# A change to a kernel

A Trainium2 kernel in raw Bass. Each change is traced through the code before it is run; then its result is given, and at the end why.

## The inputs

From the reference program:

~~~python
kernel_name = 'mk_prb_d1_jaxref_r4_488456'
_drawn_inputs = setup_inputs
def setup_inputs(seed: int=0):
    np.random.seed(seed)
    _w = jnp.asarray
    def _L0_attn_setup():
        import jax, jax.numpy as jnp
        import numpy as np
        B, L, D = (4, 1024, 256)
        LN_EPS = 1e-05
        SCAN_EPS = 1e-08
        key = jax.random.key(seed)
        ks = jax.random.split(key, 5)
        s = 1.0 / np.sqrt(D)
        return {'X': jax.random.normal(ks[0], (B, L, D), dtype=jnp.float32), 'Wa': jax.random.normal(ks[1], (D, D), dtype=jnp.float32) * s, 'ba': jnp.zeros((D,), dtype=jnp.float32), 'Wb': jax.random.normal(ks[2], (D, D), dtype=jnp.float32) * s, 'bb': jnp.zeros((D,), dtype=jnp.float32), 'Wc': jax.random.normal(ks[3], (D, D), dtype=jnp.float32) * s, 'bc': jnp.zeros((D,), dtype=jnp.float32), 'gamma': jnp.ones((D,), dtype=jnp.float32), 'beta': jnp.zeros((D,), dtype=jnp.float32), 'h0': jax.random.normal(ks[4], (1, D), dtype=jnp.float32)}
    _L0_attn_in = _L0_attn_setup()
    def _L0_ffn_setup():
        import jax, jax.numpy as jnp
        import numpy as np
        EMB = 256
        FF = 4 * EMB
        def _ternary(w):
            scale = jnp.maximum(jnp.mean(jnp.abs(w)), 1e-08)
            w_t = jnp.clip(jnp.round(w / scale), -1.0, 1.0)
            return w + jax.lax.stop_gradient(w_t - w)
        key = jax.random.key(seed)
        kx, k1, k2, kb1, kb2 = jax.random.split(key, 5)
        x = jax.random.normal(kx, (4, 512, EMB), dtype=jnp.float32)
        lim1 = 1.0 / np.sqrt(EMB)
        lim2 = 1.0 / np.sqrt(FF)
        W1 = jax.random.uniform(k1, (FF, EMB), jnp.float32, -lim1, lim1)
        b1 = jax.random.uniform(kb1, (FF,), jnp.float32, -lim1, lim1)
        W2 = jax.random.uniform(k2, (EMB, FF), jnp.float32, -lim2, lim2)
        b2 = jax.random.uniform(kb2, (EMB,), jnp.float32, -lim2, lim2)
        return {'x': x, 'W1': W1, 'b1': b1, 'W2': W2, 'b2': b2}
    _L0_ffn_in = _L0_ffn_setup()
    _d = {'L0_attn_X': _L0_attn_in['X'], 'L0_attn_Wa': _L0_attn_in['Wa'], 'L0_attn_ba': _L0_attn_in['ba'], 'L0_attn_Wb': _L0_attn_in['Wb'], 'L0_attn_bb': _L0_attn_in['bb'], 'L0_attn_Wc': _L0_attn_in['Wc'], 'L0_attn_bc': _L0_attn_in['bc'], 'L0_attn_gamma': _L0_attn_in['gamma'], 'L0_attn_beta': _L0_attn_in['beta'], 'L0_attn_h0': _L0_attn_in['h0'], 'L0_ffn_W1': _L0_ffn_in['W1'], 'L0_ffn_b1': _L0_ffn_in['b1'], 'L0_ffn_W2': _L0_ffn_in['W2'], 'L0_ffn_b2': _L0_ffn_in['b2']}
    _x0 = _d['L0_attn_X']
    _d['L0_attn_X'] = jax.random.normal(jax.random.fold_in(jax.random.key(seed), 1), (4, 1024, 256), dtype=_x0.dtype)
    del _x0
    return _d
def setup_inputs(seed=0):
    import zlib
    import numpy as np
    out = dict(_drawn_inputs(seed))
    spreads = {'L0_attn_ba': (0.0, 0.8),
     'L0_attn_bb': (0.0, 2.0),
     'L0_attn_bc': (0.0, 2.0),
     'L0_attn_gamma': (1.0, 0.6),
     'L0_attn_beta': (0.0, 0.8)}
    factors = {'L0_attn_Wa': 8.0,
     'L0_attn_Wb': 8.0,
     'L0_attn_Wc': 8.0,
     'L0_attn_h0': 39.373,
     'L0_ffn_b1': 24.272,
     'L0_ffn_b2': 64.0}
    for name, (base, spread) in spreads.items():
        noise = np.random.default_rng([zlib.crc32(name.encode()), seed]).standard_normal(out[name].shape)
        drawn = base * np.exp(spread * noise) if base else spread * noise
        out[name] = jnp.asarray(drawn.astype(out[name].dtype))
    for name, factor in factors.items():
        out[name] = (out[name] * factor).astype(out[name].dtype)
    return out
~~~

## The kernel

This version passes the check below. Parts that the changes do not touch are left out, as marked.

~~~python
from contextlib import ExitStack
import concourse.bass as bass
from concourse import mybir
P = 128
ALU = mybir.AluOpType
ACT = mybir.ActivationFunctionType
F32 = mybir.dt.float32
F16 = mybir.dt.float16
LN_EPS = 1e-5
SCAN_EPS = 1e-8
TERNARY_EPS = 1e-8
ROW_SCALE = 2.0**10
WEIGHT_SCALE = 2.0**6
PROJ_SCALE = ROW_SCALE * WEIGHT_SCALE
G_BUFFERS = 4
ZN_POOL = 4
PIECES = 4
def build(nc, X, Wa, ba, Wb, bb, Wc, bc, gamma, beta, h0, W1, b1, W2, b2, out):
    TILES, L, D = X.shape
    FF = W1.shape[0]
    SUBS = L // P
    KB = D // P
    FB = FF // P
    HALF = L // 2
    NPROJ = 3 * KB
    BN = 6
    assert L == 1024 and KB == 2 and FB == 8 and TILES >= 3
    PROJ_BIAS, STATE0, B2, B1 = 0, NPROJ, NPROJ + KB, NPROJ + 2 * KB
    NPAR = B1 + FB
    x_rows = X.rearrange("b (s p) d -> p b s d", p=P)
    out_rows = out.rearrange("b (s p) d -> p b s d", p=P)
    with ExitStack() as ctx:
        def sb(name, shape, dt=F32):
            return ctx.enter_context(nc.sbuf_tensor(name, shape, dt))
        def sem(name):
            return ctx.enter_context(nc.semaphore(name))
        slot = [ctx.enter_context(nc.psum_tensor(f"slot{i}", [P, L], F32)) for i in range(4)]
        rows = sb("rows", [P, TILES * SUBS * D])
        xn = sb("xn", [P, SUBS, D])
        zn = sb("zn", [P, SUBS, D])
        x_hi = sb("x_hi", [P, KB, L], F16)
        x_lo = sb("x_lo", [P, KB, L], F16)
        z_hi = sb("z_hi", [P, KB, L], F16)
        z_lo = sb("z_lo", [P, KB, L], F16)
        decay = sb("decay", [P, KB, L])
        inverse = sb("inverse", [P, KB, L])
        state = sb("state", [P, KB, L])
# ... lines 48 to 52 left out
        halves = sb("halves", [P, 4, SUBS])
# ... lines 54 to 56 left out
        scalars = sb("scalars", [P, 6, SUBS])
        var_eps, both_eps, rstd, rstd_both, std, rstd_n = (scalars[:, i, :] for i in range(6))
        minus_half = sb("minus_half", [P, SUBS])
        ident = sb("ident", [P, P])
        ident16 = sb("ident16", [P, P], F16)
        averager = sb("averager", [P, P])
        gamma_rows = sb("gamma_rows", [KB, P])
# ... lines 64 to 67 left out
        par = sb("par", [P, NPAR])
# ... lines 69 to 77 left out
        w1_below = g_lo[:, 2:4, :].rearrange("p a b -> p (a b)")
        w2_rows = state[:].rearrange("p a b -> p (a b)")
        w2_tern = sb("w2_tern", [P, FF * KB], F16)
        w2_held = sb("w2_held", [P, FF * KB])
        magnitudes = gelu[:, 0:2, :].rearrange("p a b -> p (a b)")
        abs_sums = sb("abs_sums", [P, 2])
        threshold = sb("threshold", [P, 2])
        minus_threshold = sb("minus_threshold", [P, 2])
        w1T = sb("w1T", [P, KB, FF], F16)
        w2T = sb("w2T", [P, FB, D], F16)
# ... lines 88 to 96 left out
        pool_consts = sem("pool_consts")
# ... lines 98 to 127 left out
        xn_done = sem("xn_done")
        zn_done = sem("zn_done")
        zn_pool_done = sem("zn_pool_done")
        residual_done = sem("residual_done")
        z_turned = sem("z_turned")
        x_turned = sem("x_turned")
        z_hi_done = sem("z_hi_done")
        z_lo_done = sem("z_lo_done")
        x_hi_done = sem("x_hi_done")
        x_lo_done = sem("x_lo_done")
        gate_summed = sem("gate_summed")
        gate_done = sem("gate_done")
        in_summed = sem("in_summed")
        read_summed = sem("read_summed")
# ... lines 142 to 144 left out
        term_done = sem("term_done")
        sum_done = sem("sum_done")
        state_done = sem("state_done")
        read_done = sem("read_done")
# ... lines 149 to 152 left out
        down_summed = sem("down_summed")
        last_summed = sem("last_summed")
        mixed_done = sem("mixed_done")
# ... lines 156 to 158 left out
        def tile_rows(t, first, n):
            return rows[:, bass.ds(t * (SUBS * D) + first * D, n * D)]
        @block.sync
        def _(sp):
            n = SUBS // PIECES
            for i in range(PIECES):
                sp.dma_start(tile_rows(0, i * n, n).rearrange("p (s d) -> p s d", d=D),
                             x_rows[:, 0, i * n:(i + 1) * n, :]).then_inc(piece_loaded[i], 16)
            for i, w in enumerate((Wa, Wb, Wc)):
                sp.dma_start(w_proj[:, i * KB:(i + 1) * KB, :],
                             w.rearrange("(k p) d -> p k d", p=P)).then_inc(proj_loaded, 16)
            sp.dma_start(w1_rows.rearrange("p (f d) -> p f d", d=D),
                         W1.rearrange("(f p) d -> p f d", p=P)).then_inc(w1_loaded, 16)
            sp.dma_start(w2_rows.rearrange("p (k f) -> p k f", f=FF),
                         W2.rearrange("(k p) f -> p k f", p=P)).then_inc(w2_loaded, 16)
            for at, v in ((PROJ_BIAS, ba), (PROJ_BIAS + KB, bb), (PROJ_BIAS + 2 * KB, bc),
                          (STATE0, h0.rearrange("a d -> (a d)")), (B2, b2), (B1, b1)):
                n = v.shape[0] // P
                sp.dma_start(par_rows[at:at + n, :], v.rearrange("(k p) -> k p", p=P)).then_inc(par_loaded, 16)
            sp.wait_ge(w2_loaded, 16)
            for t in range(1, TILES):
                if t > 1:
                    sp.wait_ge(x_loaded, 16 * (t - 1))
                sp.dma_start(tile_rows(t, 0, SUBS).rearrange("p (s d) -> p s d", d=D),
                             x_rows[:, t]).then_inc(x_loaded, 16)
            with sp.Fori(0, TILES) as t:
                for half in range(2):
                    sp.wait_ge(out_done, t * 2 + half + 1)
                    n = SUBS // 2
                    sp.dma_start(out_rows[:, bass.ds(t, 1), half * n:(half + 1) * n, :],
                                 tile_rows(t, half * n, n).rearrange("p (b s d) -> p b s d", b=1, d=D)
                                 ).then_inc(out_stored, 16)
            sp.wait_ge(out_stored, 16 * 2 * TILES)
        @block.gpsimd
        def _(pool):
            nc.gpsimd.memset(ident[:], 0.0).then_inc(ident_started, 1)
            pool.wait_ge(ident_started, 1)
            nc.gpsimd.affine_select(out=ident[:], in_=ident[:], compare_op=ALU.not_equal, fill=1.0,
                                    base=0, pattern=[[-1, P]], channel_multiplier=1).then_inc(ident_made, 1)
            nc.gpsimd.memset(minus_half[:], -0.5).then_inc(pool_consts, 1)
            nc.gpsimd.memset(averager[:], 1.0 / (FF * D)).then_inc(pool_consts, 1)
            nc.gpsimd.memset(zeros[:], 0.0).then_inc(pool_consts, 1)
            def norm_scalars(g, s0=0, s1=SUBS):
                n = 4 * g
                c = slice(s0, s1)
                pool.wait_ge(moments_done, 4 * g + 4)
                nc.gpsimd.tensor_tensor(rstd[:, c], var_eps[:, c], minus_half[:, c], ALU.pow).then_inc(scalars_done, 1)
                nc.gpsimd.tensor_tensor(rstd_both[:, c], both_eps[:, c], minus_half[:, c],
                                        ALU.pow).then_inc(scalars_done, 1)
                pool.wait_ge(scalars_done, n + 1)
                nc.gpsimd.tensor_tensor(std[:, c], var_eps[:, c], rstd[:, c], ALU.mult).then_inc(scalars_done, 1)
                pool.wait_ge(scalars_done, n + 3)
                nc.gpsimd.tensor_tensor(rstd_n[:, c], rstd_both[:, c], std[:, c], ALU.mult).then_inc(scalars_done, 1)
            def residuals(t):
                for half in range(2):
                    n = SUBS // 2
                    pool.wait_ge(xn_done, SUBS * t + n * (half + 1))
                    r = tile_rows(t, half * n, n)
                    nc.gpsimd.tensor_tensor(r, r, xn[:, half * n:(half + 1) * n, :].rearrange("p s d -> p (s d)"),
                                            ALU.add).then_inc(residual_done, 1)
            def tile(t, last):
                for f in range(FB):
                    if f == G_BUFFERS and not last:
                        norm_scalars(t + 2)
                    pool.wait_ge(g_hi_done, FB * t + f + 1)
                    nc.gpsimd.tensor_tensor(g_lo[:, f, :], gelu[:, f % G_BUFFERS, :], g_hi[:, f, :],
                                            ALU.subtract).then_inc(g_lo_done, 1)
                if not last:
                    residuals(t + 1)
            pool.wait_ge(pool_consts, 1)
            norm_scalars(0, 0, SUBS // 2)
            norm_scalars(1, SUBS // 2, SUBS)
            pool.wait_ge(scalars_done, 8)
            for s in range(SUBS - ZN_POOL, SUBS):
                pool.wait_ge(xn_done, s + 1)
                nc.gpsimd.tensor_scalar(zn[:, s, :], xn[:, s, :], rstd_n[:, s:s + 1], 1.0,
                                        ALU.mult, ALU.mult).then_inc(zn_pool_done, 1)
            residuals(0)
            pool.wait_ge(threshold_ready, 2)
            nc.gpsimd.tensor_scalar(w2_held[:], w2_rows, threshold[:, 1:2], minus_threshold[:, 1:2],
                                    ALU.min, ALU.max).then_inc(w2_held_done, 1)
            pool.wait_ge(w2_held_done, 1)
            nc.gpsimd.tensor_tensor(w2_held[:], w2_rows, w2_held[:], ALU.subtract).then_inc(w2_excess_done, 1)
            tile(0, False)
            with pool.Fori(1, TILES - 1) as t:
                tile(t, False)
            tile(TILES - 1, True)
        @block.scalar
        def _(act):
            act.dma_start(gamma_rows[:], gamma.rearrange("(k p) -> k p", p=P)).then_inc(gamma_loaded, 16)
            act.dma_start(beta_rows[:], beta.rearrange("(a d) -> a d", a=1).broadcast_to([P, D])
                          ).then_inc(beta_loaded, 16)
            act.wait_ge(ident_made, 1)
            nc.scalar.copy(ident16[:], ident[:]).then_inc(ident16_made, 1)
            def second_norm(g, t, subs=SUBS):
                act.wait_ge(scalars_done, 4 * g + 4)
                for s in range(subs):
                    act.wait_ge(xn_done, SUBS * t + s + 1)
                    nc.scalar.mul(zn[:, s, :], xn[:, s, :], rstd_n[:, s:s + 1]).then_inc(zn_done, 1)
            def high_part(t, k, turned, hi, done, at=2):
                act.wait_ge(turned, KB * t + k + 1)
                nc.scalar.activation(hi[:, k, :], slot[at + k][:], ACT.Copy, scale=ROW_SCALE).then_inc(done, 1)
            second_norm(0, 0, SUBS - ZN_POOL)
            act.wait_ge(par_scaled, 1)
            for k in range(KB):
                act.wait_ge(proj_turned, k + 1)
                nc.scalar.activation(w_hi[:, k, :], slot[k][:, 0:NPROJ * P], ACT.Copy,
                                     scale=gamma_scaled[:, k:k + 1]).then_inc(proj_hi, 1)
            def magnitude_sums(m, w, loaded):
                act.wait_ge(loaded, 16)
                if m:
                    act.wait_ge(abs_summed, m)
                nc.scalar.activation(magnitudes, w, ACT.Abs, accum_out=abs_sums[:, m:m + 1]).then_inc(abs_summed, 1)
            magnitude_sums(0, w1_rows, w1_loaded)
            for k in range(KB):
                high_part(0, k, x_turned, x_hi, x_hi_done)
            for k in range(KB):
                high_part(0, k, z_turned, z_hi, z_hi_done, at=0)
            magnitude_sums(1, w2_rows, w2_loaded)
            def tile(t, first, last):
                for e in range(KB):
                    if first and e == 1:
                        act.wait_ge(w1_turned, 1)
                        nc.scalar.copy(w1T[:, 0, :], slot[0][:, 0:HALF].bitcast(F16)).then_inc(w1_placed, 1)
                    act.wait_ge(gate_summed, KB * t + e + 1)
                    nc.scalar.activation(decay[:, e, :], slot[2 + e][:], ACT.Sigmoid, bias=bias_proj[:, e:e + 1],
                                         scale=1.0 / PROJ_SCALE).then_inc(gate_done, 1)
                def g_high(f):
                    act.wait_ge(gelu_done, FB * t + f + 1)
                    nc.scalar.copy(g_hi[:, f, :], gelu[:, f % G_BUFFERS, :]).then_inc(g_hi_done, 1)
                for f in range(FB):
                    act.wait_ge(up_summed, FB * t + f + 1)
                    if f >= G_BUFFERS:
                        act.wait_ge(g_lo_done, FB * t + f - G_BUFFERS + 1)
                    nc.scalar.activation(gelu[:, f % G_BUFFERS, :], slot[f % 4][:], ACT.Gelu,
                                         bias=par[:, B1 + f:B1 + f + 1], scale=1.0 / ROW_SCALE).then_inc(gelu_done, 1)
                    if f >= 1:
                        g_high(f - 1)
                g_high(FB - 1)
                if first:
                    act.wait_ge(w2_excess_done, 1)
                    nc.scalar.activation(w2_tern[:], w2_held[:], ACT.Sign).then_inc(w2_ternary_ready, 1)
                    act.wait_ge(w2_turned, 1)
                    nc.scalar.copy(w2T[:].rearrange("p a b -> p (a b)"), slot[1][:].bitcast(F16)
                                   ).then_inc(w2_placed, 1)
                if not last:
                    second_norm(t + 2, t + 1)
                    for k in range(KB):
                        high_part(t + 1, k, z_turned, z_hi, z_hi_done)
                    for k in range(KB):
                        high_part(t + 1, k, x_turned, x_hi, x_hi_done)
            act.wait_ge(bias_ready, 1)
            tile(0, True, False)
            with act.Fori(1, TILES - 1) as t:
                tile(t, False, False)
            tile(TILES - 1, False, True)
        @block.tensor
        def _(pe):
            def turn_norm(t, k, src, produced, turned, at=2):
                if produced is not None:
                    pe.wait_ge(*produced)
                for s in range(SUBS):
                    mm = nc.tensor.transpose(slot[at + k][:, s * P:(s + 1) * P], src[:, s, k * P:(k + 1) * P], ident[:])
                mm.then_inc(turned, 1)
            def project(dst, j, summed, low=None):
                passes = [(w, z, k) for w, z in ((w_hi, z_hi), (w_lo, z_hi), (w_hi, z_lo)) for k in range(KB)]
                for n, (w, z, k) in enumerate(passes):
                    if low is not None and n == 2 * KB:
                        pe.wait_ge(z_lo_done, low)
                    for half in range(2):
                        c = slice(half * HALF, (half + 1) * HALF)
                        mm = nc.tensor.matmul(dst[:, c], w[:, k, j * P:(j + 1) * P], z[:, k, c],
                                              start=(n == 0), stop=(n == len(passes) - 1))
                mm.then_inc(summed, 1)
            pe.wait_ge(ident_made, 1)
            pe.wait_ge(gamma_loaded, 16)
# ... lines 335 to 340 left out
            def average_magnitude(m, at):
                pe.wait_ge(abs_summed, m + 1)
                nc.tensor.matmul(slot[at][:, 0:1], averager[:], abs_sums[:, m:m + 1],
                                 start=True, stop=True).then_inc(mean_abs, 1)
# ... lines 345 to 353 left out
            def turn_w2():
                pe.wait_ge(w2_ternary_ready, 1)
                turned = slot[1][:].bitcast(F16)
                for f in range(FB):
                    for k in range(KB):
                        mm = nc.tensor.transpose(turned[:, f * D + k * P:f * D + (k + 1) * P],
                                                 w2_tern[:, k * FF + f * P:k * FF + (f + 1) * P], ident16[:])
                mm.then_inc(w2_turned, 1)
            pe.wait_ge(par_scaled, 1)
            turn_norm(0, 0, xn, (xn_done, SUBS), x_turned)
            turn_norm(0, 1, xn, None, x_turned)
            pe.wait_ge(proj_lo, 1)
            pe.wait_ge(zn_pool_done, ZN_POOL)
            turn_norm(0, 0, zn, (zn_done, SUBS - ZN_POOL), z_turned, at=0)
            pe.wait_ge(pool_consts, 2)
            pe.wait_ge(proj_lo, 2)
            average_magnitude(0, 1)
            pe.wait_ge(mean_floored, 1)
            turn_norm(0, 1, zn, None, z_turned, at=0)
            def turn_small():
                pe.wait_ge(z_lo_done, KB)
                pe.wait_ge(par_loaded, 16 * 6)
                nc.tensor.transpose(slot[1][:, HALF:HALF + NPAR], par_rows[:], ident[0:NPAR, 0:NPAR]
                                    ).then_inc(par_turned, 1)
                average_magnitude(1, 1)
            def turn_out(t, half, mixed, at=0):
                pe.wait_ge(mixed_done, mixed)
                for s in range(SUBS // 2):
                    for e in range(KB):
                        tok = (half * (SUBS // 2) + s) * P
                        mm = nc.tensor.transpose(slot[at + half][:, s * D + e * P:s * D + (e + 1) * P],
                                                 state[:, e, tok:tok + P], ident[:])
                mm.then_inc(out_turned, 1)
            def down(t, k, halves, summed):
                for f in range(FB):
                    pe.wait_ge(g_lo_done, FB * t + f + 1)
                    for g in (g_hi, g_lo):
                        for half in halves:
                            c = slice(half * HALF, (half + 1) * HALF)
                            mm = nc.tensor.matmul(slot[k][:, c], w2T[:, f, k * P:(k + 1) * P], g[:, f, c],
                                                  start=(f == 0 and g is g_hi), stop=(f == FB - 1 and g is g_lo))
                mm.then_inc(summed, 1)
            def tile(t, first, last):
                for e in range(KB):
                    pe.wait_ge(z_hi_done, KB * t + KB)
                    pe.wait_ge(x_lo_done, KB * t + e + 1)
                    project(slot[2 + e], e, gate_summed, low=KB * t + KB)
                    if first and e == 0:
                        turn_small()
                if first:
                    turn_w1()
                for f in range(FB):
                    if f < 2:
                        if first:
                            pe.wait_ge(w1_placed, 1)
                            pe.wait_ge(w1_rest_placed, 1)
                            pe.wait_ge(par_ready, 1)
                            pe.wait_ge(mean_floored, 2)
                        else:
                            pe.wait_ge(mixed_done, KB * t - KB + f + 1)
                    elif f < 4:
                        pe.wait_ge(gate_done, KB * t + f - 2 + 1)
                    else:
                        pe.wait_ge(gelu_done, FB * t + f - 4 + 1)
                    dst = slot[f % 4]
                    for k in range(KB):
                        for n, xs in enumerate((x_hi, x_lo)):
                            for half in range(2):
                                c = slice(half * HALF, (half + 1) * HALF)
                                mm = nc.tensor.matmul(dst[:, c], w1T[:, k, f * P:(f + 1) * P], xs[:, k, c],
                                                      start=(k == 0 and n == 0), stop=(k == KB - 1 and n == 1))
                    mm.then_inc(up_summed, 1)
                if not first:
                    for half in range(2):
                        pe.wait_ge(gelu_done, FB * t + 5 + half)
                        turn_out(t - 1, half, KB * t)
                pe.wait_ge(gelu_done, FB * t + 7)
                project(slot[2], KB, in_summed)
                pe.wait_ge(gelu_done, FB * t + 8)
                project(slot[3], 2 * KB, read_summed)
                if first:
                    turn_w2()
                else:
                    pe.wait_ge(out_done, 2 * t - 1)
                project(slot[0], KB + 1, in_summed)
                if first:
                    pe.wait_ge(w2_placed, 1)
                else:
                    pe.wait_ge(out_done, 2 * t)
                project(slot[1], 2 * KB + 1, read_summed)
                if not last:
                    pe.wait_ge(term_done, KB * t + 1)
                    turn_norm(t + 1, 0, zn, (zn_done, SUBS * (t + 2) - ZN_POOL), z_turned)
                    pe.wait_ge(read_done, KB * t + 1)
                    turn_norm(t + 1, 1, zn, None, z_turned)
                    pe.wait_ge(term_done, KB * t + 2)
                    down(t, 0, (0, 1), down_summed)
                    for k in range(KB):
                        pe.wait_ge(z_lo_done, KB * t + KB + k + 1)
                        turn_norm(t + 1, k, xn, None, x_turned)
                    pe.wait_ge(read_done, KB * t + 2)
                    down(t, 1, (0, 1), down_summed)
            tile(0, True, False)
            with pe.Fori(1, TILES - 1) as t:
                tile(t, False, False)
            t = TILES - 1
            tile(t, False, True)
            for half in range(2):
                for k in range(KB):
                    if half == 0:
                        pe.wait_ge((term_done, read_done)[k], KB * t + 2)
                    down(t, k, (half,), last_summed)
                    if half == 1 and k == 0:
                        turn_out(t, 0, KB * t + 2, at=2)
            turn_out(t, 1, KB * t + 4, at=2)
        @block.vector
        def _(dve):
# ... lines 471 to 474 left out
            ALL = slice(0, SUBS)
# ... lines 476 to 493 left out
            def variances_both_eps(g, c=ALL):
                dve.wait_ge(moments_done, 4 * g + 3)
                nc.vector.scalar_tensor_tensor(both_eps[:, c], var_eps[:, c], LN_EPS, var[:, c],
                                               ALU.mult, ALU.add).then_inc(moments_done, 1)
            def first_norm(g, t, s0=0, s1=SUBS):
                dve.wait_ge(scalars_done, 4 * g + 1)
                for s in range(s0, s1):
                    nc.vector.tensor_scalar(xn[:, s, :], tile_rows(t, s, 1), mean[:, s:s + 1], rstd[:, s:s + 1],
                                            ALU.subtract, ALU.mult).then_inc(xn_done, 1)
            def low_part(t, k, hi_done, hi, lo, done, at=2):
                dve.wait_ge(hi_done, KB * t + k + 1)
                nc.vector.scalar_tensor_tensor(lo[:, k, :], slot[at + k][:], ROW_SCALE, hi[:, k, :],
                                               ALU.mult, ALU.subtract).then_inc(done, 1)
            for g in range(2):
                for s in range(g * SUBS // 2, (g + 1) * SUBS // 2):
                    if s % (SUBS // PIECES) == 0:
# ... lines 510 to 530 left out
            def thresholds(m, at):
                dve.wait_ge(mean_abs, m + 1)
                nc.vector.tensor_scalar(threshold[:, m:m + 1], slot[at][:, 0:1], TERNARY_EPS, 0.5,
                                        ALU.max, ALU.mult).then_inc(mean_floored, 1)
                dve.wait_ge(mean_floored, m + 1)
                nc.vector.tensor_scalar(minus_threshold[:, m:m + 1], threshold[:, m:m + 1], -1.0, None,
                                        ALU.mult).then_inc(threshold_ready, 1)
            thresholds(0, 1)
            for k in range(KB):
                low_part(0, k, x_hi_done, x_hi, x_lo, x_lo_done)
            for k in range(KB):
                low_part(0, k, z_hi_done, z_hi, z_lo, z_lo_done, at=0)
            dve.wait_ge(threshold_ready, 1)
            nc.vector.tensor_scalar(w1_below, w1_rows, minus_threshold[:, 0:1], None,
                                    ALU.is_lt).then_inc(w1_compared, 1)
# ... lines 546 to 554 left out
            dve.wait_ge(bias_summed, 1)
            nc.vector.tensor_scalar(bias_scaled[:], bias_proj[:], PROJ_SCALE, None, ALU.mult).then_inc(bias_ready, 1)
            dve.wait_ge(w1_compared, 1)
            nc.vector.scalar_tensor_tensor(w1_tern, w1_rows, threshold[:, 0:1], w1_below,
                                           ALU.is_gt, ALU.subtract).then_inc(ternary_ready, 1)
            dve.wait_ge(pool_consts, 3)
            def decay_product(t, e):
                dve.wait_ge(gate_done, KB * t + e + 1)
                nc.vector.tensor_tensor_scan(decay[:, e, :], decay[:, e, :], zeros[:], 1.0,
                                             ALU.mult, ALU.add).then_inc(decay_done, 1)
            def shift_decay(t, e):
                dve.wait_ge(decay_done, KB * t + e + 1)
# ... lines 567 to 574 left out
            def finish_rows(t, half, at=0):
                dve.wait_ge(out_turned, 2 * t + half + 1)
                n = SUBS // 2
                r = tile_rows(t, half * n, n)
                nc.vector.tensor_tensor(r, slot[at + half][:], r, ALU.add).then_inc(out_done, 1)
            def tile(t, first, last):
# ... lines 581 to 611 left out
                for e in range(KB):
# ... lines 613 to 625 left out
                    nc.vector.scalar_tensor_tensor(state[:, e, :], slot[read_slot[e]][:],
                                                   bias_scaled[:, 2 * KB + e:2 * KB + e + 1], state[:, e, :],
                                                   ALU.add, ALU.mult).then_inc(read_done, 1)
                if not last:
                    for k in range(KB):
                        low_part(t + 1, k, z_hi_done, z_hi, z_lo, z_lo_done)
                    mix(0, slice(0, L), down_summed, n + 1)
                    for k in range(KB):
                        low_part(t + 1, k, x_hi_done, x_hi, x_lo, x_lo_done)
                    mix(1, slice(0, L), down_summed, n + 2)
            def mix(e, c, summed, count):
                dve.wait_ge(summed, count)
                nc.vector.scalar_tensor_tensor(state[:, e, c], slot[e][:, c], par[:, B2 + e:B2 + e + 1],
                                               state[:, e, c], ALU.add, ALU.add).then_inc(mixed_done, 1)
            tile(0, True, False)
            with dve.Fori(1, TILES - 1) as t:
                tile(t, False, False)
            t = TILES - 1
            tile(t, False, True)
            dve.wait_ge(read_done, KB * t + KB)
            for half in range(2):
                for e in range(KB):
                    mix(e, slice(half * HALF, (half + 1) * HALF), last_summed, KB * half + e + 1)
                    if half == 1 and e == 0:
                        finish_rows(t, 0, at=2)
            finish_rows(t, 1, at=2)
_INS = ["L0_attn_X", "L0_attn_Wa", "L0_attn_ba", "L0_attn_Wb", "L0_attn_bb", "L0_attn_Wc", "L0_attn_bc",
        "L0_attn_gamma", "L0_attn_beta", "L0_attn_h0", "L0_ffn_W1", "L0_ffn_b1", "L0_ffn_W2", "L0_ffn_b2"]
def kernel(**inputs):
# ... lines 655 to 660 left out
    for name in _INS:
        a = _np.ascontiguousarray(inputs[name])
        arrays[f"in_{name}_dram"] = a
        args.append(nc.dram_tensor(f"in_{name}_dram", a.shape, _mybir.dt.from_np(a.dtype), kind="ExternalInput").ap())
    shape = inputs["L0_attn_X"].shape
    args.append(nc.dram_tensor("out_dram", shape, _mybir.dt.float32, kind="ExternalOutput").ap())
# ... lines 667 to 670 left out
~~~

## The check

Each version is built for the chip and then run in the instruction-level simulator with its race detector on. The run must end, and the outputs must be finite and agree with the reference within bounds. A version can fail by a data race, a semaphore race, a deadlock, NaN or inf, wrong values, a read of memory that it has not written, or a refusal by the build. The simulator fills memory that was never written with NaN and refuses most reads of bytes that still belong to an earlier tile. The race detector takes semaphore waits and drains, with what follows from them, as order. Queue order serves between TensorE's matmuls and transposes, except in the row-tile case below; on another engine it does not order a compute instruction's write after an earlier compute instruction's read, whatever the distance. It also counts as data races, when nothing orders them, two engines on one PSUM bank and 32-partition quadrant, reads included; two matmuls from different row tiles of one tiling mode into one bank and quadrant; and two Pool instructions in which different Q7 cores both read or both write the same 16 partitions, the cores being counted from each operand's start partition. A wait on an engine's compute instruction covers its earlier compute instructions. Most reads of SBUF or PSUM bytes last written under another tensor's name are refused, padding included.

## Change 1, to the kernel above

~~~diff
--- before.py
+++ after.py
@@ -24,7 +24,7 @@
     HALF = L // 2
     NPROJ = 3 * KB
     BN = 6
-    assert L == 1024 and KB == 2 and FB == 8 and TILES >= 3
+    assert L == 1024 and KB == 2 and FB == 8 and FF == L and TILES >= 3
     PROJ_BIAS, STATE0, B2, B1 = 0, NPROJ, NPROJ + KB, NPROJ + 2 * KB
     NPAR = B1 + FB
     x_rows = X.rearrange("b (s p) d -> p b s d", p=P)
@@ -38,10 +38,10 @@
         rows = sb("rows", [P, TILES * SUBS * D])
         xn = sb("xn", [P, SUBS, D])
         zn = sb("zn", [P, SUBS, D])
-        x_hi = sb("x_hi", [P, KB, L], F16)
-        x_lo = sb("x_lo", [P, KB, L], F16)
-        z_hi = sb("z_hi", [P, KB, L], F16)
-        z_lo = sb("z_lo", [P, KB, L], F16)
+        x_hi = sb("x_hi", [P, SUBS, KB, P], F16)
+        x_lo = sb("x_lo", [P, SUBS, KB, P], F16)
+        z_hi = sb("z_hi", [P, SUBS, KB, P], F16)
+        z_lo = sb("z_lo", [P, SUBS, KB, P], F16)
         decay = sb("decay", [P, KB, L])
         inverse = sb("inverse", [P, KB, L])
         state = sb("state", [P, KB, L])
@@ -57,6 +57,7 @@
         scalars = sb("scalars", [P, 6, SUBS])
         var_eps, both_eps, rstd, rstd_both, std, rstd_n = (scalars[:, i, :] for i in range(6))
         minus_half = sb("minus_half", [P, SUBS])
+        row_scale = sb("row_scale", [P, SUBS])
         ident = sb("ident", [P, P])
         ident16 = sb("ident16", [P, P], F16)
         averager = sb("averager", [P, P])
@@ -78,7 +79,10 @@
         w1_below = g_lo[:, 2:4, :].rearrange("p a b -> p (a b)")
         w2_rows = state[:].rearrange("p a b -> p (a b)")
         w2_tern = sb("w2_tern", [P, FF * KB], F16)
-        w2_held = sb("w2_held", [P, FF * KB])
+        w2_held = sb("w2_held", [P, SUBS * D])
+        z_hi_rows, z_lo_rows = (zn[:, i * SUBS // 2:(i + 1) * SUBS // 2, :].rearrange("p s d -> p (s d)").bitcast(F16)
+                                for i in range(2))
+        x_hi_rows, x_lo_rows = (w2_held[:, i * L:(i + 1) * L].bitcast(F16) for i in range(2))
         magnitudes = gelu[:, 0:2, :].rearrange("p a b -> p (a b)")
         abs_sums = sb("abs_sums", [P, 2])
         threshold = sb("threshold", [P, 2])
@@ -135,6 +139,14 @@
         z_lo_done = sem("z_lo_done")
         x_hi_done = sem("x_hi_done")
         x_lo_done = sem("x_lo_done")
+        z_hi_made = sem("z_hi_made")
+        z_lo_made = sem("z_lo_made")
+        x_hi_made = sem("x_hi_made")
+        x_lo_made = sem("x_lo_made")
+        z_hi_turned = sem("z_hi_turned")
+        z_lo_turned = sem("z_lo_turned")
+        x_hi_turned = sem("x_hi_turned")
+        x_lo_turned = sem("x_lo_turned")
         gate_summed = sem("gate_summed")
         gate_done = sem("gate_done")
         in_summed = sem("in_summed")
@@ -181,13 +193,28 @@
                     sp.wait_ge(x_loaded, 16 * (t - 1))
                 sp.dma_start(tile_rows(t, 0, SUBS).rearrange("p (s d) -> p s d", d=D),
                              x_rows[:, t]).then_inc(x_loaded, 16)
-            with sp.Fori(0, TILES) as t:
+            def store(t):
                 for half in range(2):
                     sp.wait_ge(out_done, t * 2 + half + 1)
                     n = SUBS // 2
-                    sp.dma_start(out_rows[:, bass.ds(t, 1), half * n:(half + 1) * n, :],
-                                 tile_rows(t, half * n, n).rearrange("p (b s d) -> p b s d", b=1, d=D)
+                    sp.dma_start(out_rows[:, t, half * n:(half + 1) * n, :],
+                                 tile_rows(t, half * n, n).rearrange("p (s d) -> p s d", d=D)
                                  ).then_inc(out_stored, 16)
+            def turn_parts(t):
+                sp.wait_ge(read_summed, KB * t + KB)
+                for src, dst, made, count, turned in (
+                        (z_hi_rows, z_hi, z_hi_made, SUBS * t + SUBS, z_hi_turned),
+                        (x_hi_rows, x_hi, x_hi_made, t + 1, x_hi_turned),
+                        (z_lo_rows, z_lo, z_lo_made, SUBS * t + SUBS, z_lo_turned),
+                        (x_lo_rows, x_lo, x_lo_made, t + 1, x_lo_turned)):
+                    sp.wait_ge(made, count)
+                    sp.dma_start_transpose(dst[:].rearrange("p s k q -> p (s k) q"), src).then_inc(turned, 16)
+            for t in range(TILES):
+                if t >= 1:
+                    store(t - 1)
+                if t < TILES - 1:
+                    turn_parts(t)
+            store(TILES - 1)
             sp.wait_ge(out_stored, 16 * 2 * TILES)
         @block.gpsimd
         def _(pool):
@@ -196,18 +223,21 @@
             nc.gpsimd.affine_select(out=ident[:], in_=ident[:], compare_op=ALU.not_equal, fill=1.0,
                                     base=0, pattern=[[-1, P]], channel_multiplier=1).then_inc(ident_made, 1)
             nc.gpsimd.memset(minus_half[:], -0.5).then_inc(pool_consts, 1)
+            nc.gpsimd.memset(row_scale[:], ROW_SCALE).then_inc(pool_consts, 1)
             nc.gpsimd.memset(averager[:], 1.0 / (FF * D)).then_inc(pool_consts, 1)
             nc.gpsimd.memset(zeros[:], 0.0).then_inc(pool_consts, 1)
             def norm_scalars(g, s0=0, s1=SUBS):
-                n = 4 * g
+                n = 5 * g
                 c = slice(s0, s1)
                 pool.wait_ge(moments_done, 4 * g + 4)
                 nc.gpsimd.tensor_tensor(rstd[:, c], var_eps[:, c], minus_half[:, c], ALU.pow).then_inc(scalars_done, 1)
                 nc.gpsimd.tensor_tensor(rstd_both[:, c], both_eps[:, c], minus_half[:, c],
                                         ALU.pow).then_inc(scalars_done, 1)
-                pool.wait_ge(scalars_done, n + 1)
+                pool.wait_ge(scalars_done, n + 2)
                 nc.gpsimd.tensor_tensor(std[:, c], var_eps[:, c], rstd[:, c], ALU.mult).then_inc(scalars_done, 1)
-                pool.wait_ge(scalars_done, n + 3)
+                nc.gpsimd.tensor_tensor(rstd_both[:, c], rstd_both[:, c], row_scale[:, c],
+                                        ALU.mult).then_inc(scalars_done, 1)
+                pool.wait_ge(scalars_done, n + 4)
                 nc.gpsimd.tensor_tensor(rstd_n[:, c], rstd_both[:, c], std[:, c], ALU.mult).then_inc(scalars_done, 1)
             def residuals(t):
                 for half in range(2):
@@ -225,10 +255,10 @@
                                             ALU.subtract).then_inc(g_lo_done, 1)
                 if not last:
                     residuals(t + 1)
-            pool.wait_ge(pool_consts, 1)
+            pool.wait_ge(pool_consts, 2)
             norm_scalars(0, 0, SUBS // 2)
             norm_scalars(1, SUBS // 2, SUBS)
-            pool.wait_ge(scalars_done, 8)
+            pool.wait_ge(scalars_done, 10)
             for s in range(SUBS - ZN_POOL, SUBS):
                 pool.wait_ge(xn_done, s + 1)
                 nc.gpsimd.tensor_scalar(zn[:, s, :], xn[:, s, :], rstd_n[:, s:s + 1], 1.0,
@@ -250,15 +280,14 @@
                           ).then_inc(beta_loaded, 16)
             act.wait_ge(ident_made, 1)
             nc.scalar.copy(ident16[:], ident[:]).then_inc(ident16_made, 1)
-            def second_norm(g, t, subs=SUBS):
-                act.wait_ge(scalars_done, 4 * g + 4)
-                for s in range(subs):
-                    act.wait_ge(xn_done, SUBS * t + s + 1)
-                    nc.scalar.mul(zn[:, s, :], xn[:, s, :], rstd_n[:, s:s + 1]).then_inc(zn_done, 1)
-            def high_part(t, k, turned, hi, done, at=2):
-                act.wait_ge(turned, KB * t + k + 1)
-                nc.scalar.activation(hi[:, k, :], slot[at + k][:], ACT.Copy, scale=ROW_SCALE).then_inc(done, 1)
-            second_norm(0, 0, SUBS - ZN_POOL)
+            def high_part(k, turned, hi, done, at, scale):
+                act.wait_ge(turned, k + 1)
+                nc.scalar.activation(hi[:, :, k, :], slot[at + k][:].rearrange("p (s q) -> p s q", q=P), ACT.Copy,
+                                     scale=scale).then_inc(done, 1)
+            act.wait_ge(scalars_done, 5)
+            for s in range(SUBS - ZN_POOL):
+                act.wait_ge(xn_done, s + 1)
+                nc.scalar.mul(zn[:, s, :], xn[:, s, :], rstd_n[:, s:s + 1]).then_inc(zn_done, 1)
             act.wait_ge(par_scaled, 1)
             for k in range(KB):
                 act.wait_ge(proj_turned, k + 1)
@@ -271,9 +300,9 @@
                 nc.scalar.activation(magnitudes, w, ACT.Abs, accum_out=abs_sums[:, m:m + 1]).then_inc(abs_summed, 1)
             magnitude_sums(0, w1_rows, w1_loaded)
             for k in range(KB):
-                high_part(0, k, x_turned, x_hi, x_hi_done)
+                high_part(k, x_turned, x_hi, x_hi_done, 2, ROW_SCALE)
             for k in range(KB):
-                high_part(0, k, z_turned, z_hi, z_hi_done, at=0)
+                high_part(k, z_turned, z_hi, z_hi_done, 0, 1.0)
             magnitude_sums(1, w2_rows, w2_loaded)
             def tile(t, first, last):
                 for e in range(KB):
@@ -302,11 +331,13 @@
                     nc.scalar.copy(w2T[:].rearrange("p a b -> p (a b)"), slot[1][:].bitcast(F16)
                                    ).then_inc(w2_placed, 1)
                 if not last:
-                    second_norm(t + 2, t + 1)
-                    for k in range(KB):
-                        high_part(t + 1, k, z_turned, z_hi, z_hi_done)
-                    for k in range(KB):
-                        high_part(t + 1, k, x_turned, x_hi, x_hi_done)
+                    act.wait_ge(scalars_done, 5 * t + 15)
+                    for s in range(SUBS):
+                        act.wait_ge(xn_done, SUBS * t + SUBS + s + 1)
+                        nc.scalar.mul(z_hi_rows[:, s * D:(s + 1) * D], xn[:, s, :], rstd_n[:, s:s + 1]
+                                      ).then_inc(z_hi_made, 1)
+                    nc.scalar.activation(x_hi_rows, xn[:].rearrange("p s d -> p (s d)"), ACT.Copy,
+                                         scale=ROW_SCALE).then_inc(x_hi_made, 1)
             act.wait_ge(bias_ready, 1)
             tile(0, True, False)
             with act.Fori(1, TILES - 1) as t:
@@ -314,20 +345,20 @@
             tile(TILES - 1, False, True)
         @block.tensor
         def _(pe):
-            def turn_norm(t, k, src, produced, turned, at=2):
-                if produced is not None:
-                    pe.wait_ge(*produced)
+            def turn_norm(k, src, turned, at):
                 for s in range(SUBS):
                     mm = nc.tensor.transpose(slot[at + k][:, s * P:(s + 1) * P], src[:, s, k * P:(k + 1) * P], ident[:])
                 mm.then_inc(turned, 1)
+            def half_subs(half):
+                return slice(half * SUBS // 2, (half + 1) * SUBS // 2)
             def project(dst, j, summed, low=None):
                 passes = [(w, z, k) for w, z in ((w_hi, z_hi), (w_lo, z_hi), (w_hi, z_lo)) for k in range(KB)]
                 for n, (w, z, k) in enumerate(passes):
                     if low is not None and n == 2 * KB:
-                        pe.wait_ge(z_lo_done, low)
+                        pe.wait_ge(*low)
                     for half in range(2):
                         c = slice(half * HALF, (half + 1) * HALF)
-                        mm = nc.tensor.matmul(dst[:, c], w[:, k, j * P:(j + 1) * P], z[:, k, c],
+                        mm = nc.tensor.matmul(dst[:, c], w[:, k, j * P:(j + 1) * P], z[:, half_subs(half), k, :],
                                               start=(n == 0), stop=(n == len(passes) - 1))
                 mm.then_inc(summed, 1)
             pe.wait_ge(ident_made, 1)
@@ -360,16 +391,18 @@
                                                  w2_tern[:, k * FF + f * P:k * FF + (f + 1) * P], ident16[:])
                 mm.then_inc(w2_turned, 1)
             pe.wait_ge(par_scaled, 1)
-            turn_norm(0, 0, xn, (xn_done, SUBS), x_turned)
-            turn_norm(0, 1, xn, None, x_turned)
+            pe.wait_ge(xn_done, SUBS)
+            turn_norm(0, xn, x_turned, 2)
+            turn_norm(1, xn, x_turned, 2)
             pe.wait_ge(proj_lo, 1)
             pe.wait_ge(zn_pool_done, ZN_POOL)
-            turn_norm(0, 0, zn, (zn_done, SUBS - ZN_POOL), z_turned, at=0)
-            pe.wait_ge(pool_consts, 2)
+            pe.wait_ge(zn_done, SUBS - ZN_POOL)
+            turn_norm(0, zn, z_turned, 0)
+            pe.wait_ge(pool_consts, 3)
             pe.wait_ge(proj_lo, 2)
             average_magnitude(0, 1)
             pe.wait_ge(mean_floored, 1)
-            turn_norm(0, 1, zn, None, z_turned, at=0)
+            turn_norm(1, zn, z_turned, 0)
             def turn_small():
                 pe.wait_ge(z_lo_done, KB)
                 pe.wait_ge(par_loaded, 16 * 6)
@@ -384,20 +417,25 @@
                         mm = nc.tensor.transpose(slot[at + half][:, s * D + e * P:s * D + (e + 1) * P],
                                                  state[:, e, tok:tok + P], ident[:])
                 mm.then_inc(out_turned, 1)
-            def down(t, k, halves, summed):
+            def down(t, k, dst, halves, summed):
                 for f in range(FB):
                     pe.wait_ge(g_lo_done, FB * t + f + 1)
                     for g in (g_hi, g_lo):
                         for half in halves:
                             c = slice(half * HALF, (half + 1) * HALF)
-                            mm = nc.tensor.matmul(slot[k][:, c], w2T[:, f, k * P:(k + 1) * P], g[:, f, c],
+                            mm = nc.tensor.matmul(dst[:, c], w2T[:, f, k * P:(k + 1) * P], g[:, f, c],
                                                   start=(f == 0 and g is g_hi), stop=(f == FB - 1 and g is g_lo))
                 mm.then_inc(summed, 1)
             def tile(t, first, last):
                 for e in range(KB):
-                    pe.wait_ge(z_hi_done, KB * t + KB)
-                    pe.wait_ge(x_lo_done, KB * t + e + 1)
-                    project(slot[2 + e], e, gate_summed, low=KB * t + KB)
+                    if first:
+                        pe.wait_ge(z_hi_done, KB)
+                        pe.wait_ge(x_lo_done, e + 1)
+                        project(slot[2 + e], e, gate_summed, low=(z_lo_done, KB))
+                    else:
+                        pe.wait_ge(z_hi_turned, 16 * t)
+                        pe.wait_ge(mixed_done, KB * t - KB + e + 1)
+                        project(slot[2 + e], e, gate_summed, low=(z_lo_turned, 16 * t))
                     if first and e == 0:
                         turn_small()
                 if first:
@@ -410,7 +448,9 @@
                             pe.wait_ge(par_ready, 1)
                             pe.wait_ge(mean_floored, 2)
                         else:
-                            pe.wait_ge(mixed_done, KB * t - KB + f + 1)
+                            pe.wait_ge(x_hi_turned, 16 * t)
+                            pe.wait_ge(x_lo_turned, 16 * t)
+                            pe.wait_ge((term_done, read_done)[f], KB * t)
                     elif f < 4:
                         pe.wait_ge(gate_done, KB * t + f - 2 + 1)
                     else:
@@ -420,7 +460,7 @@
                         for n, xs in enumerate((x_hi, x_lo)):
                             for half in range(2):
                                 c = slice(half * HALF, (half + 1) * HALF)
-                                mm = nc.tensor.matmul(dst[:, c], w1T[:, k, f * P:(f + 1) * P], xs[:, k, c],
+                                mm = nc.tensor.matmul(dst[:, c], w1T[:, k, f * P:(f + 1) * P], xs[:, half_subs(half), k, :],
                                                       start=(k == 0 and n == 0), stop=(k == KB - 1 and n == 1))
                     mm.then_inc(up_summed, 1)
                 if not first:
@@ -443,16 +483,9 @@
                 project(slot[1], 2 * KB + 1, read_summed)
                 if not last:
                     pe.wait_ge(term_done, KB * t + 1)
-                    turn_norm(t + 1, 0, zn, (zn_done, SUBS * (t + 2) - ZN_POOL), z_turned)
+                    down(t, 0, slot[2], (0, 1), down_summed)
                     pe.wait_ge(read_done, KB * t + 1)
-                    turn_norm(t + 1, 1, zn, None, z_turned)
-                    pe.wait_ge(term_done, KB * t + 2)
-                    down(t, 0, (0, 1), down_summed)
-                    for k in range(KB):
-                        pe.wait_ge(z_lo_done, KB * t + KB + k + 1)
-                        turn_norm(t + 1, k, xn, None, x_turned)
-                    pe.wait_ge(read_done, KB * t + 2)
-                    down(t, 1, (0, 1), down_summed)
+                    down(t, 1, slot[3], (0, 1), down_summed)
             tile(0, True, False)
             with pe.Fori(1, TILES - 1) as t:
                 tile(t, False, False)
@@ -462,7 +495,7 @@
                 for k in range(KB):
                     if half == 0:
                         pe.wait_ge((term_done, read_done)[k], KB * t + 2)
-                    down(t, k, (half,), last_summed)
+                    down(t, k, slot[k], (half,), last_summed)
                     if half == 1 and k == 0:
                         turn_out(t, 0, KB * t + 2, at=2)
             turn_out(t, 1, KB * t + 4, at=2)
@@ -496,14 +529,14 @@
                 nc.vector.scalar_tensor_tensor(both_eps[:, c], var_eps[:, c], LN_EPS, var[:, c],
                                                ALU.mult, ALU.add).then_inc(moments_done, 1)
             def first_norm(g, t, s0=0, s1=SUBS):
-                dve.wait_ge(scalars_done, 4 * g + 1)
+                dve.wait_ge(scalars_done, 5 * g + 1)
                 for s in range(s0, s1):
                     nc.vector.tensor_scalar(xn[:, s, :], tile_rows(t, s, 1), mean[:, s:s + 1], rstd[:, s:s + 1],
                                             ALU.subtract, ALU.mult).then_inc(xn_done, 1)
-            def low_part(t, k, hi_done, hi, lo, done, at=2):
-                dve.wait_ge(hi_done, KB * t + k + 1)
-                nc.vector.scalar_tensor_tensor(lo[:, k, :], slot[at + k][:], ROW_SCALE, hi[:, k, :],
-                                               ALU.mult, ALU.subtract).then_inc(done, 1)
+            def low_part(k, hi_done, hi, lo, done, at, scale):
+                dve.wait_ge(hi_done, k + 1)
+                nc.vector.scalar_tensor_tensor(lo[:, :, k, :], slot[at + k][:].rearrange("p (s q) -> p s q", q=P),
+                                               scale, hi[:, :, k, :], ALU.mult, ALU.subtract).then_inc(done, 1)
             for g in range(2):
                 for s in range(g * SUBS // 2, (g + 1) * SUBS // 2):
                     if s % (SUBS // PIECES) == 0:
@@ -537,9 +570,9 @@
                                         ALU.mult).then_inc(threshold_ready, 1)
             thresholds(0, 1)
             for k in range(KB):
-                low_part(0, k, x_hi_done, x_hi, x_lo, x_lo_done)
+                low_part(k, x_hi_done, x_hi, x_lo, x_lo_done, 2, ROW_SCALE)
             for k in range(KB):
-                low_part(0, k, z_hi_done, z_hi, z_lo, z_lo_done, at=0)
+                low_part(k, z_hi_done, z_hi, z_lo, z_lo_done, 0, 1.0)
             dve.wait_ge(threshold_ready, 1)
             nc.vector.tensor_scalar(w1_below, w1_rows, minus_threshold[:, 0:1], None,
                                     ALU.is_lt).then_inc(w1_compared, 1)
@@ -557,7 +590,7 @@
             dve.wait_ge(w1_compared, 1)
             nc.vector.scalar_tensor_tensor(w1_tern, w1_rows, threshold[:, 0:1], w1_below,
                                            ALU.is_gt, ALU.subtract).then_inc(ternary_ready, 1)
-            dve.wait_ge(pool_consts, 3)
+            dve.wait_ge(pool_consts, 4)
             def decay_product(t, e):
                 dve.wait_ge(gate_done, KB * t + e + 1)
                 nc.vector.tensor_tensor_scan(decay[:, e, :], decay[:, e, :], zeros[:], 1.0,
@@ -627,15 +660,19 @@
                                                    bias_scaled[:, 2 * KB + e:2 * KB + e + 1], state[:, e, :],
                                                    ALU.add, ALU.mult).then_inc(read_done, 1)
                 if not last:
-                    for k in range(KB):
-                        low_part(t + 1, k, z_hi_done, z_hi, z_lo, z_lo_done)
-                    mix(0, slice(0, L), down_summed, n + 1)
-                    for k in range(KB):
-                        low_part(t + 1, k, x_hi_done, x_hi, x_lo, x_lo_done)
-                    mix(1, slice(0, L), down_summed, n + 2)
-            def mix(e, c, summed, count):
+                    for s in range(SUBS):
+                        dve.wait_ge(z_hi_made, SUBS * t + s + 1)
+                        nc.vector.scalar_tensor_tensor(z_lo_rows[:, s * D:(s + 1) * D], xn[:, s, :], rstd_n[:, s:s + 1],
+                                                       z_hi_rows[:, s * D:(s + 1) * D], ALU.mult, ALU.subtract
+                                                       ).then_inc(z_lo_made, 1)
+                    dve.wait_ge(x_hi_made, t + 1)
+                    nc.vector.scalar_tensor_tensor(x_lo_rows, xn[:].rearrange("p s d -> p (s d)"), ROW_SCALE,
+                                                   x_hi_rows, ALU.mult, ALU.subtract).then_inc(x_lo_made, 1)
+                    for e in range(KB):
+                        mix(e, slot[2 + e], slice(0, L), down_summed, n + e + 1)
+            def mix(e, src, c, summed, count):
                 dve.wait_ge(summed, count)
-                nc.vector.scalar_tensor_tensor(state[:, e, c], slot[e][:, c], par[:, B2 + e:B2 + e + 1],
+                nc.vector.scalar_tensor_tensor(state[:, e, c], src[:, c], par[:, B2 + e:B2 + e + 1],
                                                state[:, e, c], ALU.add, ALU.add).then_inc(mixed_done, 1)
             tile(0, True, False)
             with dve.Fori(1, TILES - 1) as t:
@@ -645,7 +682,7 @@
             dve.wait_ge(read_done, KB * t + KB)
             for half in range(2):
                 for e in range(KB):
-                    mix(e, slice(half * HALF, (half + 1) * HALF), last_summed, KB * half + e + 1)
+                    mix(e, slot[e], slice(half * HALF, (half + 1) * HALF), last_summed, KB * half + e + 1)
                     if half == 1 and e == 0:
                         finish_rows(t, 0, at=2)
             finish_rows(t, 1, at=2)
~~~

### Trace

1. The hunks in order.
- The assert gains `FF == L`.
- `x_hi`, `x_lo`, `z_hi`, `z_lo` become `[P, SUBS, KB, P]`, same bytes.
- `row_scale` is new, 32 bytes a partition.
- `w2_held` is respelled `SUBS * D`. `z_*_rows` are F16 views of `zn`, `x_*_rows` of `w2_held`.
- Eight semaphores are added.
- SP: unrolled `store`, new `turn_parts` with four transposing DMAs.
- Pool: `row_scale` memset, five increments a group in `norm_scalars`.
- ACT: later tiles write row-major high parts. DVE: row-major low parts, and `mix` takes its source slot.
- PE: later `turn_norm` calls go, `down` moves to slots 2 and 3, gate and up waits change.

2. Shapes. `zn[:, 0:4, :]` is 4·256 = 1024 fp32, bitcast to 2048 F16, which is SUBS·D. `w2_held[:, 0:1024]` gives the same. FF·KB = 2048 = SUBS·D, so `w2_held` is unchanged in size. The transposing DMA takes [128, 2048] to [128, 16, 128]. Source column s·256 + k·128 + d belongs to block s·2+k, and `"p s k q -> p (s k) q"` puts it at `[d, s, k, q]`. The consumer reads `z[:, half_subs(half), k, :]`: four blocks of 128 tokens, 512 columns, matching `dst[:, c]`. The orders agree.

3. Is the DMA legal? The Trainium skill's DMA page asks for an HWDGE issuer, 2-byte data, an SBUF destination, partitions in multiples of 16 and 32-byte alignment; SP, F16 and 128 partitions meet that. All four transposes a tile come from SP, one stream, so the page's warning on two transposing streams does not arise.

4. Constants. `pool_consts` now counts minus_half, row_scale, averager, zeros. The waits become Pool 2, PE 3, DVE 4, each covering its consumer.

5. `norm_scalars`, n = 5g. At g=0: rstd and rstd_both give 1, 2; wait 2; std and the in-place scale give 3, 4; wait 4; rstd_n gives 5. At g=1, waits 7 and 9 need every increment issued so far. `first_norm` waits `5 * g + 1`, the rstd. ACT waits 5 for columns 0:4 and Pool 10 for 4:8. In tile t, g=t+2 ends at 5t+15, which ACT waits for. The counts agree.

6. Scaling. Now rstd_n carries 1024, so tile 0's `zn` is scaled, and `high_part` and `low_part` use 1.0 for z. The x parts keep ROW_SCALE. Later tiles form `xn*rstd_n` rounded to F16 and `xn*rstd_n - z_hi`. PROJ_SCALE stays right, and normalised values times 1024 fit F16.

7. Does ACT overwrite `zn` in tile 0 before PE has read it? ACT's `high_part` waited `z_turned` 1 and 2. PE itself waited `zn_pool_done` and `zn_done`, so Pool's writes are covered as well. DVE writes `z_lo_rows` after `z_hi_made`, hence after the same point.

8. `w2_held`: ACT's Sign reads it, and later ACT writes `x_hi_rows` over it. Queue order would not serve. Between them stands `act.wait_ge(w2_turned, 1)`, and PE issued `turn_w2` after `w2_ternary_ready`, the Sign's increment. DVE's `x_lo_rows` write waits `x_hi_made`. Both are ordered.

9. `xn`. In tile t, DVE reads it for z_lo and x_lo, then rewrites it in tile t+1. What orders this same-engine write after the read? x_lo's `x_lo_made` lets SP transpose; PE waits `x_lo_turned` 16(t+1) before up f=0; up_summed reaches gelu, then g_hi. Pool runs `norm_scalars` after g_hi of f=3, and `first_norm` waits on its result. ACT's reads precede `x_hi_made`, which DVE waited. The same chain protects rstd_n. Part of `tile` on DVE is left out, including the wait for Pool's residual reads.

10. Reusing the row buffers. ACT rewrites `z_hi_rows` in tile t after `scalars_done` 5t+15. By step 9's chain PE has by then waited all four turned semaphores at 16t, so the DMAs have read. DVE's read of `z_hi_rows` preceded `z_lo_made`, which SP waited.

11. DMA destinations. `turn_parts(t)` first waits `read_summed` KB·t+KB, the last projection of tile t. PE order places all projections and up matmuls before it. Tile 0's ACT and DVE writes were waited through z_hi_done, z_lo_done and x_lo_done. Two DMAs on one semaphore are never in flight together: turn_parts(1) waits `read_summed` 4, which follows PE's waits for 16.

12. PSUM. `down(t, 0, slot[2])` waits `term_done` 2t+1 and `down(t, 1, slot[3])` waits `read_done` 2t+1, the readers of the e=0 projections in those slots. The next gate into slot 2+e waits `mixed_done` 2t-2+e+1: at t=1, 1 and 2. Up f=0, 1 into slots 0, 1 wait `term_done` and `read_done` at 2t, the e=1 readers, since mix no longer reads there. The tail keeps slot[k] behind 2t+2, then uses slots 2, 3 for `turn_out`. No uncovered bank access appears.

13. Does it deadlock? SP runs turn_parts(0), store(0), turn_parts(1), and so on. store(0) needs `out_done` 1 and 2 from DVE in tile 1, which needs PE's `turn_out` after tile 0's mixes; none of that needs turn_parts(1). In tile t, ACT's z_hi waits only on Pool and DVE results, DVE's mix waits on `down`, and `down` waits on g_lo and the e=0 results. The last tile issues no turn and waits 16(TILES-1), exactly what was issued. Every wait has its producer.

14. Removed waits: later `z_turned`, `x_turned` and `zn_done` had PE as producer or consumer and are replaced throughout the printed lines. Could an unprinted DVE line still use an old count? Nothing printed indicates one.

15. Weighing: no fault is found. The riskiest accesses are ACT's `x_hi_rows` over `w2_held`, closed by `act.wait_ge(w2_turned, 1)`, and the reuse of `xn`, closed through `pe.wait_ge(x_lo_turned, 16 * t)`. What remains is the builder's treatment of the transposing DMA and the left-out DVE lines. The forecast is a pass.

Verdict before the run: it passes the check (chance of passing: 77 in 100).

### Result

The version failed with a data race.

~~~text
RaceCondition: Single-core race (core 0)
READ(state) without proper synchronization with prior op WRITE(state) which is DVE instruction #94, but this READ is only synchronized with DVE instructions through #93.
Prior Instruction I-1633 : DVE TensorScalarPtr wait:S[read_summed]>=2 out=[dt.float32@state_set+1024:[[2048, 128], [1, 1024]]] in=[dt.float32@slot1_set:[[1024, 128], [1, 1024]], dt.float32@bias_scaled_set+5:[[6, 128], [1, 1]], dt.float32@state_set+1024:[[2048, 128], [1, 1024]]] op0=AluOpType.add reverse0=False op1=AluOpType.mult reverse1=False apply_transpose=False is_tensor_scalar_addr=False is_scalar_tensor_tensor=True is_tensor_tensor_scan=False negate_second_output=False  update:S[read_done]++1
Current Instruction I-1655 : DVE TensorScalarPtr wait:S[down_summed]>=2 out=[dt.float32@state_set+1024:[[2048, 128], [1, 1024]]] in=[dt.float32@slot3_set:[[1024, 128], [1, 1024]], dt.float32@par_set+9:[[18, 128], [1, 1]], dt.float32@state_set+1024:[[2048, 128], [1, 1024]]] op0=AluOpType.add reverse0=False op1=AluOpType.add reverse1=False apply_transpose=False is_tensor_scalar_addr=False is_scalar_tensor_tensor=True is_tensor_tensor_scan=False negate_second_output=False  update:S[mixed_done]++1
~~~

## Trying a fix

The message sets I-1633, the `read_summed`>=2 product that writes `state[:, 1, :]` and raises `read_done` to 2, against I-1655, the `mix` that reads those bytes at `down_summed`>=2. Both are DVE, and queue order is not enough. Before the change PE waited `read_done` `KB * t + 2` ahead of `down(t, 1, ...)`, so `down_summed` carried the product's completion. The change moved that sum to `slot[3]` and waits only `KB * t + 1`, enough for the slot's reader but not for `state`. Likewise `down` for k=0 now precedes any wait on that tile's `read_done`; left-out waits likely cover it. The repair must order both products before the mixes. A DVE wait for `KB * t + KB` does so, as the tail already does, and leaves PE's waits as changed.

~~~diff
--- before.py
+++ after.py
@@ -669,4 +669,5 @@
                     nc.vector.scalar_tensor_tensor(x_lo_rows, xn[:].rearrange("p s d -> p (s d)"), ROW_SCALE,
                                                    x_hi_rows, ALU.mult, ALU.subtract).then_inc(x_lo_made, 1)
+                    dve.wait_ge(read_done, KB * t + KB)
                     for e in range(KB):
                         mix(e, slot[2 + e], slice(0, L), down_summed, n + e + 1)
~~~

Each tile raises `read_done` twice before the new wait, so `KB * t + KB` is reached without any later instruction, and no deadlock arises. Both `mix` calls then follow both writes of `state`. PE's early start into slots 2 and 3 stays. The count holds in the loop as well. The remaining risk is a second fault behind this first stop: the transposing DMAs and the left-out DVE lines in later tiles. A pass is likely. Chance of passing: 82 in 100.

The patched version passed the check.

The run confirms the cause: with `dve.wait_ge(read_done, KB * t + KB)` ahead of the mixes the check passes; the patched version was not run on a chip. The order is real and keeps the change whole. `mix(0, ...)` now also waits for the e = 1 product, which it does not read. Waiting for `KB * t + 2` on PE before the second `down` would order `mix(1, ...)` too (not run), but would hold that sum back. The report names `mix(1, ...)`, not `mix(0, ...)` before it, which fits the guess that left-out waits order `mix(0, ...)` after its own product; those lines are not printed.

## Why change 1 failed

The rule that decides the case is the check's own: on DVE, order comes from waits and drains and what follows from them, and queue order does not put a read after an earlier write of the same bytes. In the passing kernel the order went through PE: `pe.wait_ge(read_done, KB * t + 2)` stood before the second `down`, so the wait for `down_summed` inherited it.

On a chip harm is unlikely (not run): the Trainium skill's VectorE page measures stale same-engine reads between consecutive instructions and says one intervening DVE op removes them. Here eight z_lo steps, one x_lo step and mix 0 intervene. The page still says AWS's compiler wants a semaphore.

The trace in hindsight. Step 12 quoted the deciding number, "`down(t, 1, slot[3])` waits `read_done` 2t+1", but asked only whether the slots' readers had finished. It treated a wait lowered from 2t+2 as if it had protected PSUM alone, although `mix` also reads `state[:, e, c]`.

Step 14 listed the removed waits as `z_turned`, `x_turned` and `zn_done`, omitting the removed `pe.wait_ge(term_done, KB * t + 2)` and `pe.wait_ge(read_done, KB * t + 2)`. No step visited the order between the last read step and `mix(1, ...)`.

The printed code showed it: `.then_inc(read_done, 1)` stands on the write of `state[:, e, :]`, and the tail has its own `dve.wait_ge(read_done, KB * t + KB)` before its mixes. The `not last` branch had no such line until the patched version. Step 15's "no fault is found" fell with it.

To carry over. When a producer's wait on another engine's count is lowered or removed, check every consumer that inherited order through that producer's semaphore, including the waited engine's own later reads of SBUF it wrote, not just the PSUM bank being freed.
